# A change to a kernel

A Trainium2 kernel in raw Bass. Each change is traced through the code before it is run; then its result is given, and at the end why.

## The inputs

From the reference program:

~~~python
kernel_name = 'mk_decoder_postln_d2_seqx_r8_7a09f6'
~~~

The reference program's inputs, by name, type and shape:

~~~text
x: float32 [64, 64, 128]
ctx_1024: float32 [64, 64, 128]
mask_BxS2_bk0: bool [64, 64]
L0_attn_w_qkv: float32 [128, 384]
L0_attn_w_proj: float32 [128, 128]
L0_attn_b_proj: float32 [128]
L0_xattn_Wq: float32 [128, 128]
L0_xattn_Wk: float32 [128, 128]
L0_xattn_Wv: float32 [128, 128]
L0_xattn_Wo: float32 [128, 128]
L0_xattn_bo: float32 [128]
L0_ffn_fast_b: float32 [16, 16]
L0_ffn_w_fc: float32 [512, 128]
L0_ffn_w_proj: float32 [128, 512]
L0_ffn_u: float32 [512, 16]
L0_ffn_v: float32 [16, 128]
L0_ffn_gate: float32 []
L1_attn_Wq: float32 [128, 2048]
L1_attn_Wk: float32 [128, 2048]
L1_attn_Wv: float32 [128, 2048]
L1_attn_Wo: float32 [1024, 128]
L1_attn_lq1: float32 [64]
L1_attn_lk1: float32 [64]
L1_attn_lq2: float32 [64]
L1_attn_lk2: float32 [64]
L1_xattn_g1: float32 [128]
L1_xattn_b1: float32 [128]
L1_xattn_g2: float32 [128]
L1_xattn_b2: float32 [128]
L1_xattn_Wq: float32 [128, 1024]
L1_xattn_Wkv: float32 [128, 2048]
L1_xattn_Wout: float32 [1024, 128]
L1_ffn_router_w: float32 [128, 8]
L1_ffn_w1: float32 [8, 128, 512]
L1_ffn_b1: float32 [8, 512]
L1_ffn_w2: float32 [8, 512, 128]
L1_ffn_b2: float32 [8, 128]
~~~

## The kernel

This version passes the check below. Parts that the changes do not touch are left out, as marked.

~~~python
from contextlib import ExitStack
import concourse.bass as bass
from concourse import mybir
F32 = mybir.dt.float32
BF16 = mybir.dt.bfloat16
I32 = mybir.dt.int32
U8 = mybir.dt.uint8
U32 = mybir.dt.uint32
ALU = mybir.AluOpType
ACT = mybir.ActivationFunctionType
AX = mybir.AxisListType
P = 128
B, S, D = 64, 64, 128
NPAIR = B * S // P
H0, HD0 = 16, 8
# ... lines 16 to 21 left out
VW = 2 * HD0 + 2
LAMBDA = 0.8
def wait(eng, sem, count):
    if not isinstance(count, int) or count > 0:
        eng.wait_ge(sem, count)
def bcast_rows(ap, rows=P):
    return bass.AP(ap.tensor, ap.offset, [[0, rows]] + list(ap.ap))
class Core:
    def __init__(self, nc, ctx):
        self.nc, self.ctx, self.sems = nc, ctx, {}
        self.psum = ctx.enter_context(nc.psum_tensor("bank", [P, 8, 512], F32))
        self.bank = [self.psum[:, n, :] for n in range(8)]
        self.ident = self.sb("ident", [P, P], F32)
        self.identb = self.sb("identb", [P, P], BF16)
        self.causal = self.sb("causal", [P, S], BF16)
# ... lines 37 to 39 left out
    def sem(self, name, ctx):
        handle = self.nc.alloc_semaphore(name)
        if ctx not in self.sems:
            self.sems[ctx] = []
            ctx.callback(self.give_back, ctx)
        self.sems[ctx].append(handle)
        return handle
# ... lines 47 to 64 left out
def constants_phase(core, early):
    nc = core.nc
    with ExitStack() as ctx:
# ... lines 68 to 81 left out
        def _(pool):
# ... lines 83 to 85 left out
            for b in range(2):
                half = core.causal[b * S:(b + 1) * S, :]
                pool.wait_ge(chain, 1 + b)
                nc.gpsimd.affine_select(out=half, in_=half, compare_op=ALU.is_ge, fill=NEG, base=0,
                                        pattern=[[-1, S]], channel_multiplier=1).then_inc(chain, 1)
def low_head_phase(core, tag, x_in, kv_in, x_out, loads, transposed, causal, early):
    nc = core.nc
    cross = kv_in is not None
    with ExitStack() as ctx:
        def sb(name, shape, dt=F32):
            return core.sb(f"{tag}_{name}", shape, dt, ctx)
        def sem(name):
            return core.sem(f"{tag}_{name}", ctx)
        wq, wk, wo = sb("wq", [P, P]), sb("wk", [P, P]), sb("wo", [P, P])
        wv = sb("wv", [P, 2, P])
        head_of = sb("head_of", [P, 4])
        bias_rows = loads.tile["bias_rows"]
        low_head_weights(core, tag, loads, transposed, wq, wk, wv, wo, head_of)
        x_t = sb("x_t", [P, 2, 2, P])
        x_res = sb("x_res", [P, 2, P])
        xT = sb("xT", [P, 2, P])
        qT = sb("qT", [P, 2, P])
        kT = sb("kT", [P, 2, P])
        v_blk = sb("v_blk", [P, 2, 2, H0 // 2, VW])
        k_diag = sb("k_diag", [P, 2, 4, P])
        prob = sb("prob", [P, 2, H0, S])
        probT = sb("probT", [P, 8, P])
        row_max = sb("row_max", [P, 2, H0])
        inv_sum = sb("inv_sum", [P, 2, H0])
        o_norm = sb("o_norm", [P, 2, P])
        oT = sb("oT", [P, P])
        z = sb("z", [P, 2, P])
        stats = sb("stats", [P, 2, 6])
# ... lines 119 to 127 stand in the diff
        x_loaded = [sem(f"x_loaded{p}") for p in range(2)]
# ... lines 129 to 135 stand in the diff
        t_done, pT_ready, av_done, onorm_done = sem("t_done"), sem("pT_ready"), sem("av_done"), sem("onorm_done")
        ot_done, oT_ready, out_done = sem("ot_done"), sem("oT_ready"), sem("out_done")
        z_done, stats_done, mv_done, rstd_done, y_done = (sem("z_done"), sem("stats_done"), sem("mv_done"),
                                                          sem("rstd_done"), sem("y_done"))
        veps_done, zb_done, yc_done = sem("veps_done"), sem("zb_done"), sem("yc_done")
        block = ctx.enter_context(nc.Block())
        def slots(eng, slot):
            for i in range(-1, 8):
                slot(i, i // 2, i % 2, lambda j: 0 <= j < NPAIR)
            with eng.Fori(2, NPAIR // 4 - 1) as q:
                for m in range(4):
                    slot(4 * q + m, 2 * q + m // 2, m % 2, lambda j: True)
            for i in range(NPAIR - 4, NPAIR + 3):
                slot(i, i // 2, i % 2, lambda j: 0 <= j < NPAIR)
        def here(on, i, d):
            return on(i + d if isinstance(i, int) else 0)
        @block.sync
        def _(sp):
            def load_x(i, k, par):
                wait(sp, xt_done, i - 1)
                sp.dma_start(x_t[:, par, 0, :], x_in[bass.ds(i, 1), :, :].rearrange("o p d -> p (o d)"))\
                    .then_inc(x_loaded[par], 16)
                if cross:
                    sp.dma_start(x_t[:, par, 1, :], kv_in[bass.ds(i, 1), :, :].rearrange("o p d -> p (o d)"))\
# ... lines 160 to 173 left out
            for par in range(2):
                sp.wait_ge(stored[par], 16 * (NPAIR // 2))
        @block.tensor
        def _(pe):
            def scores(i, par):
                wait(pe, qT_ready, i + 1)
                wait(pe, kd_ready, i + 1)
                wait(pe, sub_done, 2 * i)
                for g in range(4):
                    at = slice(32 * g, 32 * (g + 1))
                    for b in range(2):
                        last = nc.tensor.matmul(
                            ps_s[g][b * S:(b + 1) * S, 0:4 * S].rearrange("p (h t) -> p h t", h=4),
                            qT[at, par, b * S:(b + 1) * S], k_diag[at, par, :, b * S:(b + 1) * S],
                            start=True, stop=not causal)
                    if not causal and g % 2:
                        last.then_inc(s_done, 1)
                if causal:
                    for g in range(4):
                        last = nc.tensor.matmul(ps_s[g][:, 0:4 * S].rearrange("p (h t) -> p h t", h=4), core.identb[:, :],
                                                core.causal[:, None, :].to_broadcast([P, 4, S]), start=False, stop=True)
                        if g % 2:
                            last.then_inc(s_done, 1)
            def slot(i, k, par, on):
                if here(on, i, 1):
                    wait(pe, x_loaded[1 - par], (32 if cross else 16) * (k + par + 1))
                    wait(pe, pT_ready, 2 * i - 2)
                    wait(pe, xT_ready, i + 1)
                    for m in range(2 if cross else 1):
                        last = nc.tensor.transpose(ps_x[:, m * P:(m + 1) * P], x_t[:, 1 - par, m, :], core.ident[:, :])
                    last.then_inc(xt_done, 1)
                if here(on, i, 0):
                    scores(i, par)
                if here(on, i, -2):
                    wait(pe, onorm_done, i - 1)
# ... lines 209 to 236 stand in the diff
                        for b in range(2):
                            last = nc.tensor.matmul(ps_o[b * S:(b + 1) * S, hp, :], probT[:, hp, b * S:(b + 1) * S],
                                                    v_blk[:, 1 - par, b, hp, :], start=True, stop=True)
                    last.then_inc(av_done, 1)
            pe.wait_ge(ones_done, 3)
# ... lines 242 to 251 stand in the diff
                if here(on, i, -2):
                    wait(act, ot_done, i - 1)
# ... lines 254 to 280 stand in the diff
        @block.vector
        def _(dve):
            def shift(i, par, c):
                half = core.psum[:, 4 + 2 * c:6 + 2 * c, 0:4 * S].rearrange("p g (h t) -> p g h t", h=4)
                top = row_max[:, par, 8 * c:8 * c + 8].rearrange("p (g h) -> p g h", g=2)
                wait(dve, s_done, 2 * i + 1 + c)
                nc.vector.tensor_reduce(top, half, AX.X, ALU.max).then_inc(max_done, 1)
                if c == 0:
                    wait(dve, t_done, 2 * i - 2)
                wait(dve, max_done, 2 * i + 1 + c)
                nc.vector.tensor_tensor(prob[:, par, 8 * c:8 * c + 8, :].rearrange("p (g h) t -> p g h t", g=2), half,
                                        top[:, :, :, None].to_broadcast([P, 2, 4, S]), ALU.subtract).then_inc(sub_done, 1)
            def slot(i, k, par, on):
                if here(on, i, -3):
                    wait(dve, stats_done, i - 2)
                if here(on, i, -2):
                    wait(dve, av_done, i - 1)
                    nc.vector.reciprocal(inv_sum[:, par, :].rearrange("p (g o) -> p g o", o=2), ps_o[:, :, 2 * HD0:VW])\
                        .then_inc(inv_done, 1)
                if here(on, i, -3):
                    nc.vector.bn_aggr(mean_var[:, 1 - par, :], stats[:, 1 - par, :]).then_inc(mv_done, 1)
                if here(on, i, -2):
                    wait(dve, ot_done, i - 3)
                    wait(dve, inv_done, i - 1)
                    nc.vector.tensor_tensor(
                        o_norm[:, par, :].rearrange("p (g o e) -> p g o e", g=H0 // 2, o=2),
                        ps_o[:, :, 0:2 * HD0].rearrange("p g (o e) -> p g o e", o=2),
                        inv_sum[:, par, :].rearrange("p (g o) -> p g o", o=2)[:, :, :, None]
                        .to_broadcast([P, H0 // 2, 2, HD0]), ALU.mult).then_inc(onorm_done, 1)
# ... lines 310 to 315 left out
                if here(on, i, -2):
                    wait(dve, zb_done, i - 1)
                    wait(dve, out_done, i - 1)
                    nc.vector.tensor_tensor(z[:, par, :], z[:, par, :], ps_out, ALU.add).then_inc(z_done, 1)
# ... lines 320 to 325 left out
            nc.vector.memset(both[:, :, 2 * HD0:VW], 0.0).then_inc(ones_done, 1)
            dve.wait_ge(ones_done, 1)
            for odd in range(2):
                nc.vector.memset(both[odd * S:(odd + 1) * S, :, 2 * HD0 + odd], 1.0).then_inc(ones_done, 1)
            slots(dve, slot)
        @block.gpsimd
        def _(pool):
            def slot(i, k, par, on):
# ... lines 334 to 338 left out
                if here(on, i, 1):
                    wait(pool, s_done, 2 * i)
                    wait(pool, kT_ready, i + 2)
                    nc.gpsimd.tensor_tensor(k_diag[:, 1 - par, :, :],
                                            kT[:, 1 - par, None, :].to_broadcast([P, 4, P]),
# ... lines 344 to 359 left out
def low_head_weights(core, tag, loads, transposed, wq, wk, wv, wo, head_of):
    nc = core.nc
    with ExitStack() as own:
# ... lines 363 to 369 left out
        def _(pe):
            if transposed:
                pe.wait_ge(loaded, loads.all)
                for n in range(4):
                    last = nc.tensor.transpose(core.bank[0][:, n * P:(n + 1) * P], raw[:, n, :], core.ident[:, :])
                last.then_inc(flat_done, 1)
        @block.vector
        def _(dve):
            nc.vector.memset(wv[:, :, :], 0.0).then_inc(copied, 1)
# ... lines 379 to 383 left out
            src = [core.bank[0][:, n * P:(n + 1) * P] if transposed else raw[:, n, :] for n in range(4)]
            for dst, n in ((wq, 0), (wk, 1), (wo, 3)):
                nc.vector.tensor_copy(dst[:, :], src[n]).then_inc(copied, 1)
            for odd in range(2):
                nc.vector.tensor_copy(
                    wv[:, odd, :].rearrange("p (g o e) -> p g o e", o=2, e=HD0)[:, :, odd, :],
                    src[2].rearrange("p (g o e) -> p g o e", o=2, e=HD0)[:, :, odd, :]).then_inc(copied, 1)
# ... lines 391 to 395 left out
        def _(pool):
            pool.wait_ge(head_done, 1)
            nc.gpsimd.affine_select(out=all_heads[:, :], in_=all_heads[:, :], compare_op=ALU.is_ge, fill=0.0,
                                    base=0, pattern=[[-HD0, H0]], channel_multiplier=1).then_inc(head_done, 1)
            pool.wait_ge(head_done, 2)
            nc.gpsimd.affine_select(out=all_heads[:, :], in_=all_heads[:, :], compare_op=ALU.is_ge, fill=0.0,
                                    base=HD0 - 1, pattern=[[HD0, H0]], channel_multiplier=-1)\
# ... lines 403 to 412 left out
def feed_forward_phase(core, x_in, x_out, loads):
    nc = core.nc
    NT = FF // P
    GP = 2
    NG = NPAIR // GP
    ternary, low_rank = loads
    R = low_rank.tile["fb"].shape[1]
    with ExitStack() as ctx:
        def sb(name, shape, dt=F32):
            return core.sb(f"ffn_{name}", shape, dt, ctx)
        def sem(name):
            return core.sem(f"ffn_{name}", ctx)
        w_hidden, w_out = sb("w_hidden", [P, FF]), sb("w_out", [P, NT, P])
        with ExitStack() as own:
# ... lines 427 to 441 left out
            def _(dve):
# ... lines 443 to 465 left out
                nc.vector.scalar_tensor_tensor(out=w_hidden[:, :], in0=core.bank[3][:, :], scalar=gate_sb[:, :],
# ... lines 467 to 469 left out
            def _(pe):
                pe.wait_ge(lr_loaded, low_rank.all)
                for t in range(NT):
                    nc.tensor.transpose(core.bank[0][0:R, t * P:(t + 1) * P], u_sb[:, t, :], core.ident[:, :])
                nc.tensor.transpose(core.bank[1][0:R, 0:R], fb_sb[:, :], core.ident[0:R, 0:R]).then_inc(ut_done, 1)
                pe.wait_ge(copied, 2)
                nc.tensor.matmul(core.bank[2][0:R, 0:D], fbT[:, :], v_sb[:, :], start=True, stop=True).then_inc(m_done, 1)
                pe.wait_ge(copied, 3)
                nc.tensor.matmul(core.bank[3][:, :], m_sb[:, :], uT[:, :], start=True, stop=True).then_inc(lr_done, 1)
                pe.wait_ge(q, 12)
                for t in range(2 * NT):
                    last = nc.tensor.transpose(core.bank[4 + t // NT][:, t % NT * P:(t % NT + 1) * P], w[:, t, :],
# ... lines 482 to 484 left out
            def _(act):
                act.wait_ge(ut_done, 1)
                nc.scalar.activation(uT[:, :], core.bank[0][0:R, :], ACT.Copy).then_inc(copied, 1)
                nc.scalar.activation(fbT[:, :], core.bank[1][0:R, 0:R], ACT.Copy).then_inc(copied, 1)
                act.wait_ge(m_done, 1)
                nc.scalar.activation(m_sb[:, :], core.bank[2][0:R, 0:D], ACT.Copy).then_inc(copied, 1)
                act.wait_ge(wt_done, 1)
                nc.scalar.activation(above[:, 0:NT, :].rearrange("p t d -> p (t d)"), core.bank[4][:, :], ACT.Copy)\
                    .then_inc(copied, 1)
                nc.scalar.activation(w_out[:, :, :].rearrange("p t d -> p (t d)"), core.bank[5][:, :], ACT.Copy)\
                    .then_inc(copied, 1)
        x = sb("x", [P, 4, GP, P])
        xT = sb("xT", [P, 2, GP * P])
# ... lines 498 to 504 left out
        ps_x, ps_out = core.bank[0], core.bank[1]
        ps_h = [core.bank[2], core.bank[3], core.bank[4], core.bank[5]]
        x_loaded = [sem(f"x_loaded{p}") for p in range(4)]
        stored = [sem(f"stored{p}") for p in range(2)]
        xt_done, xT_ready, h_done, relu_done, sq_done, out_done = (sem("xt_done"), sem("xT_ready"), sem("h_done"),
                                                                   sem("relu_done"), sem("sq_done"), sem("out_done"))
# ... lines 511 to 521 left out
        def here(on, g, d):
            return on(g + d if isinstance(g, int) else 0)
# ... lines 524 to 541 left out
        def _(pe):
            def slot(g, k, m, on):
                if here(on, g, 1):
                    wait(pe, x_loaded[(m + 1) % 4], 16 * (k + 1 + (m + 1) // 4))
                    wait(pe, xT_ready, g + 1)
                    for n in range(GP):
                        last = nc.tensor.transpose(ps_x[:, n * P:(n + 1) * P], x[:, (m + 1) % 4, n, :], core.ident[:, :])
                    last.then_inc(xt_done, 1)
                if here(on, g, 0):
                    wait(pe, xT_ready, g + 1)
                    for t in range(NT):
                        wait(pe, relu_done, NT * (g - 1) + t + 1)
                        nc.tensor.matmul(ps_h[t][:, 0:GP * P], w_hidden[:, t * P:(t + 1) * P], xT[:, m % 2, :],
                                         start=True, stop=True).then_inc(h_done, 1)
                if here(on, g, -1):
                    wait(pe, sq_done, NT * g)
                    wait(pe, z_done, g - 1)
                    for n in range(GP):
                        for t in range(NT):
                            last = nc.tensor.matmul(ps_out[:, n * P:(n + 1) * P], r2[:, (m + 1) % 2, t, n * P:(n + 1) * P],
                                                    w_out[:, t, :], start=(t == 0), stop=(t == NT - 1))
                    last.then_inc(out_done, 1)
            slots(pe, slot)
        @block.scalar
        def _(act):
            def slot(g, k, m, on):
                if here(on, g, 1):
                    wait(act, xt_done, g + 2)
                    wait(act, h_done, NT * g)
                    nc.scalar.activation(xT[:, (m + 1) % 2, :], ps_x[:, 0:GP * P], ACT.Copy).then_inc(xT_ready, 1)
# ... lines 572 to 578 left out
        def _(dve):
            def slot(g, k, m, on):
                if here(on, g, 0):
                    wait(dve, out_done, g - 1)
# ... lines 583 to 586 left out
                if here(on, g, -1):
                    o = (m + 1) % 2
                    wait(dve, out_done, g)
                    nc.vector.tensor_tensor(z[:, o, :, :], x[:, (m + 3) % 4, :, :],
                                            ps_out[:, 0:GP * P].rearrange("p (n d) -> p n d", n=GP), ALU.add)\
# ... lines 592 to 620 left out
class EarlyWeights:
    def __init__(self, core, ctx, tag, pairs_of_heads, w_q, w_k, w_v, w_o):
        self.raw = core.sb(f"{tag}_raw_qkv", [P, 3, pairs_of_heads, P], F32, ctx)
        self.wo = core.sb(f"{tag}_raw_o", [P, H1 // 2, D], F32, ctx)
# ... lines 625 to 627 left out
    def start(self, eng):
        for n, w in enumerate(self.sources[:3]):
            eng.dma_start(self.raw[:, n, :, :].rearrange("p t d -> p (t d)"), w).then_inc(self.loaded[n], 16)
        eng.dma_start(self.wo[:, :, :], self.sources[3].rearrange("(t p) d -> p t d", p=P)).then_inc(self.wo_loaded, 16)
def head_product_weights(core, tag, pairs_of_heads, early, scores_first, w_score, w_vo):
# ... lines 633 to 635 left out
    with ExitStack() as own:
        def sb(name, shape):
            return core.sb(f"{tag}w_{name}", shape, F32, own)
        def sem(name):
            return core.sem(f"{tag}w_{name}", own)
        raw, wo, loaded, wo_loaded = early.raw, early.wo, early.loaded, early.wo_loaded
# ... lines 642 to 647 left out
        def _(pe):
            for n in range(3):
                pe.wait_ge(loaded[n], 16)
                for q in range(NQ):
                    m = n * NQ + q
                    wait(pe, t_copied, m - 3)
                    for t in range(4):
                        last = nc.tensor.transpose(core.bank[m % 4][:, t * P:(t + 1) * P], raw[:, n, 4 * q + t, :],
# ... lines 656 to 659 left out
            for m, (kind, q, par) in enumerate(prods):
                wait(pe, prod_copied, m - 3)
                rows = slice(par * HD1, (par + 1) * HD1)
                for t in range(4):
                    hp = 4 * q + t
                    if kind == "vo":
                        left, right = flat[rows, 2, hp, :], wo[rows, hp % (H1 // 2), :]
# ... lines 667 to 670 left out
                    last = nc.tensor.matmul(core.bank[4 + m % 4][:, t * P:(t + 1) * P], left, right, start=True,
# ... lines 672 to 674 left out
        def _(act):
            for m in range(3 * NQ):
                act.wait_ge(t_done, m + 1)
                nc.scalar.activation(flat[:, m // NQ, m % NQ * 4:m % NQ * 4 + 4, :].rearrange("p t d -> p (t d)"),
                                     core.bank[m % 4][:, :], ACT.Copy).then_inc(t_copied, 1)
        @block.vector
        def _(dve):
            for m, (kind, q, par) in enumerate(prods):
                dve.wait_ge(prod_done, m + 1)
                src = core.bank[4 + m % 4][:, :].rearrange("p (t d) -> p t d", t=4)
                if kind == "score":
                    dst = w_score[:, :, :].rearrange("p (t o) d -> p t o d", o=2)[:, 4 * q:4 * q + 4, par, :]
                    by = float(HD1) ** -0.5
# ... lines 688 to 691 left out
def diff_weights(core, early, w_score, wv2, lam):
    nc = core.nc
    NT, NQ = H1, H1 // 4
    with ExitStack() as own:
        def sb(name, shape):
            return core.sb(f"diffw_{name}", shape, F32, own)
        def sem(name):
            return core.sem(f"diffw_{name}", own)
# ... lines 700 to 714 left out
        def _(pe):
            for m in range(2 * NQ):
# ... lines 717 to 719 left out
                for t in range(4):
                    last = nc.tensor.transpose(core.bank[m % 4][:, t * P:(t + 1) * P], raw[:, n, 4 * q + t, :],
                                               core.ident[:, :])
                last.then_inc(t_done, 1)
            for m in range(2 * NQ):
# ... lines 725 to 728 left out
                for t in range(4):
                    hp = 4 * q + t
                    last = nc.tensor.matmul(core.bank[4 + m % 4][:, t * P:(t + 1) * P], flat[rows, 1, hp, :],
# ... lines 732 to 734 left out
        def _(act):
            for m in range(2 * NQ):
                n, q = m % 2, m // 2
                act.wait_ge(t_done, m + 1)
                nc.scalar.activation(flat[:, n, 4 * q:4 * q + 4, :].rearrange("p t d -> p (t d)"),
                                     core.bank[m % 4][:, :], ACT.Copy).then_inc(t_copied, 1)
            act.wait_ge(lam_dot_done, 1)
            nc.scalar.activation(lam_exp[:, :], lam_dot[:, :], ACT.Exp).then_inc(lam_exp_done, 1)
        @block.vector
        def _(dve):
# ... lines 745 to 749 left out
            for m in range(2 * NQ):
                q, par = m // 2, m % 2
                dve.wait_ge(prod_done, m + 1)
                src = core.bank[4 + m % 4][:, :].rearrange("p (t d) -> p t d", t=4)
                dst = w_score[:, :, :].rearrange("p (t o) d -> p t o d", o=2)[:, 4 * q:4 * q + 4, par, :]
                nc.vector.tensor_scalar(dst, src, float(HD1) ** -0.5, None, ALU.mult).then_inc(prod_copied, 1)
# ... lines 756 to 766 left out
def differential_attention_phase(core, x_in, x_out, cat_out, ctx_in, a, early):
# ... lines 768 to 770 left out
    L = S // 2
    LO, WIDE = HS * L, 3 * HS * L
    with ExitStack() as ctx:
        def sb(name, shape, dt=F32):
            return core.sb(f"diff_{name}", shape, dt, ctx)
        def sem(name):
            return core.sem(f"diff_{name}", ctx)
# ... lines 778 to 780 left out
        wv = [early.raw[:, 2, 0:H1 // 2, :], wv2[:, :, :]]
        wo = early.wo
# ... lines 783 to 786 left out
        xT = sb("xT", [P, P])
        keys = sb("keys", [P, 2, HS, P])
        prob, probT = sb("prob", [P, 2, WIDE]), sb("probT", [P, 2, WIDE])
        mix = sb("mix", [P, 4, HS, 2, L])
        oT = sb("oT", [P, 2, 4, P])
# ... lines 792 to 794 left out
        ring = [core.bank[0], core.bank[1]]
        ps_hi, ps_lo = core.bank[2], core.bank[3]
        ps_mix = core.bank[4:8]
# ... lines 798 to 803 left out
        k_done, k_copied = sem("k_done"), sem("k_copied")
        s_done, max_done, sub_done, exp_done = sem("s_done"), sem("max_done"), sem("sub_done"), sem("exp_done")
# ... lines 806 to 816 left out
        def pairs(eng, pair):
            for i in range(4):
                pair(i, i % 2)
            with eng.Fori(2, NPAIR // 2 - 1) as k:
                pair(2 * k, 0)
                pair(2 * k + 1, 1)
            for i in range(NPAIR - 2, NPAIR + 2):
                pair(i, i % 2)
        def have(i, back=0):
            return not isinstance(i, int) or 0 <= i - back < NPAIR
        def more(i):
            return not isinstance(i, int) or i + 1 < NPAIR
# ... lines 829 to 831 left out
        def _(sp):
            def store_cat(i, at, tile, sem_):
                for b in range(2):
                    sp.dma_start(cat_out[bass.ds(2 * i + b, 1), at:at + S, :].rearrange("o p d -> p (o d)"),
                                 tile[b * S:(b + 1) * S, :]).then_inc(sem_, 16)
            def load_rep(i, par):
                for b in range(2):
                    src = x_in[bass.ds(i, 1), b * S:(b + 1) * S, :].rearrange("o (th p) d -> p (o th) d", p=L)
# ... lines 840 to 842 left out
            def pair(i, par):
# ... lines 844 to 859 left out
                if have(i, 2):
                    sp.wait_ge(lat_done, i - 1)
                    store_cat(i - 2, S, lat, lat_stored)
# ... lines 863 to 867 left out
            sp.wait_ge(y_stored, 16 * NPAIR)
            sp.wait_ge(lat_stored, 32 * NPAIR)
            sp.wait_ge(ctx_stored, 32 * NPAIR)
        @block.tensor
        def _(pe):
# ... lines 873 to 876 left out
            def key_bank(n, d, k, ready, count):
                wait(pe, ready, count)
                for j in range(4):
                    last = nc.tensor.matmul(ring[(k + d) % 2][:, j * P:(j + 1) * P],
                                            w_score[:, H1 * (k // 2) + HS * d + 4 * (k % 2) + j, :], xT[:, :],
                                            start=True, stop=True)
                last.then_inc(k_done, 1)
# ... lines 884 to 895 left out
            def values(n, d):
                pe.wait_ge(mix_act, 2 * (n + 1))
                pe.wait_ge(mix_dve, 2 * (n + 1))
                for t in range(4):
                    for att in range(2):
                        for par in range(2):
                            w = wv[att][:, 4 * d + t, par * HD1:(par + 1) * HD1]
# ... lines 903 to 908 left out
            def scores(n):
                pe.wait_ge(k_copied, 4 * (n + 1))
                wait(pe, sub_done, 2 * n)
                for q in range(4):
                    b, qi = q // 2, q % 2
                    nc.tensor.matmul(ps_hi[L * q:L * (q + 1), :].rearrange("p (h t) -> p h t", h=HS),
                                     xT[:, b * S + L:(b + 1) * S], keys[:, 1 - qi, :, b * S:(b + 1) * S],
                                     start=True, stop=False)
                for q in range(4):
                    b, qi = q // 2, q % 2
                    nc.tensor.matmul(ps_lo[L * q:L * (q + 1), 0:LO].rearrange("p (h t) -> p h t", h=HS),
                                     xT[:, b * S:b * S + L], keys[:, qi, :, b * S:b * S + L],
                                     start=True, stop=False)
                mask = tri[:, None, :].to_broadcast([P, HS, L])
                nc.tensor.matmul(ps_hi[:, :].rearrange("p (h t) -> p h t", h=HS)[:, :, L:S], core.identb[:, :], mask,
# ... lines 924 to 926 left out
            def pair(i, par):
                for d in range(2):
# ... lines 929 to 937 left out
                    if have(i, 1):
                        pe.wait_ge(rep_loaded[1 - par], 32 * (i + par) if isinstance(i, int) else 32 * i + 32 * par)
# ... lines 940 to 955 left out
                    if d == 1 and have(i, 1):
                        pe.wait_ge(o_copied, 2 * i)
                        for t in range(HS):
                            last = nc.tensor.matmul(ring[1][:, 0:D], oT[:, t // 4, t % 4, :], wo[:, t, :],
# ... lines 960 to 966 left out
        def _(act):
            def copy_xT(i):
                act.wait_ge(xt_done, i + 1)
                wait(act, s_done, 4 * i)
                nc.scalar.activation(xT[:, :], ring[0][:, 0:P], ACT.Copy).then_inc(xT_ready, 1)
            def copy_keys(n, d, k):
                act.wait_ge(k_done, 4 * n + k + 1)
                if k == 0:
                    wait(act, s_done, 2 * n)
                nc.scalar.activation(keys[:, k // 2, 4 * (k % 2):4 * (k % 2) + 4, :].rearrange("p h t -> p (h t)"),
                                     ring[(k + d) % 2][:, :], ACT.Copy).then_inc(k_copied, 1)
            def exps(n, d, part):
                act.wait_ge(sub_done, 2 * n + part + 1)
                cols = prob[:, d, LO:WIDE] if part == 0 else prob[:, d, 0:LO]
                nc.scalar.activation(cols, cols, ACT.Exp).then_inc(exp_done, 1)
            def pair(i, par):
                for d in range(2):
# ... lines 984 to 987 left out
                    if done:
                        exps(n - 1, 1 - d, 0)
                    if have(i):
                        copy_keys(n, d, 1)
                    if done:
                        exps(n - 1, 1 - d, 1)
                    if have(i, 1):
                        act.wait_ge(mix_done, n - 1)
                        wait(act, o_done, n - 2)
                        for q in range(2):
                            nc.scalar.activation(mix[:, q % 2::2, :, q // 2, :],
                                                 ps_mix[q][:, :].rearrange("p (f h l) -> p f h l", f=2, h=HS), ACT.Copy)\
# ... lines 1000 to 1003 left out
                    if have(i, 1):
# ... lines 1005 to 1007 left out
                        nc.scalar.activation(oT[:, d, :, :].rearrange("p t e -> p (t e)"), ring[d][:, :], ACT.Copy)\
# ... lines 1009 to 1014 left out
        def _(dve):
# ... lines 1016 to 1020 left out
            def shift(n, d):
# ... lines 1022 to 1027 left out
                nc.vector.tensor_tensor(prob[:, d, LO:WIDE].rearrange("p (th h t) -> p h th t", th=2, h=HS),
                                        hi.rearrange("p h (th t) -> p h th t", th=2),
                                        row_max[:, d, 1, :, None, None].to_broadcast([P, HS, 2, L]), ALU.subtract)\
                    .then_inc(sub_done, 1)
# ... lines 1032 to 1034 left out
                nc.vector.tensor_tensor(prob[:, d, 0:LO].rearrange("p (h t) -> p h t", h=HS), lo,
                                        row_max[:, d, 0, :, None].to_broadcast([P, HS, L]), ALU.subtract)\
                    .then_inc(sub_done, 1)
            def sums(n, d):
                dve.wait_ge(exp_done, 2 * n + 1)
                wait(dve, p_done, 2 * (n - 1))
                nc.vector.tensor_reduce(row_sum[:, d, 1, :],
                                        prob[:, d, LO:WIDE].rearrange("p (th h t) -> p h th t", th=2, h=HS),
                                        AX.XY, ALU.add).then_inc(sum_done, 1)
            def sums_low(n, d):
                dve.wait_ge(exp_done, 2 * n + 2)
                nc.vector.tensor_reduce(row_sum[:, d, 0, :], prob[:, d, 0:LO].rearrange("p (h t) -> p h t", h=HS),
# ... lines 1047 to 1049 left out
            def pair(i, par):
                for d in range(2):
# ... lines 1052 to 1100 left out
                    if done:
                        dve.wait_ge(p_done, 2 * n)
                        wait(dve, mix_done, n - 2)
                        nc.vector.transpose(probT[:, 1 - d, :], prob[:, 1 - d, :]).then_inc(pT_done, 1)
# ... lines 1105 to 1119 left out
        def _(pool):
# ... lines 1121 to 1129 left out
            def normalize(n, d):
                pool.wait_ge(inv_done, n + 1)
                nc.gpsimd.tensor_tensor(prob[:, d, 0:2 * LO].rearrange("p (g t) -> p g t", t=L),
                                        prob[:, d, 0:2 * LO].rearrange("p (g t) -> p g t", t=L),
                                        inv_sum[:, d, :, :].rearrange("p a h -> p (a h)")[:, :, None]
                                        .to_broadcast([P, 2 * HS, L]), ALU.mult).then_inc(p_done, 1)
                nc.gpsimd.tensor_tensor(prob[:, d, 2 * LO:WIDE].rearrange("p (g t) -> p g t", t=L),
                                        prob[:, d, 2 * LO:WIDE].rearrange("p (g t) -> p g t", t=L),
# ... lines 1138 to 1158 left out
def latent_attention_phase(core, x_in, x_out, cat, mask, a, early, route, xe, ye):
    nc = core.nc
    NCH = 4 * NPAIR
    T = 2 * S
    L = S // 2
    with ExitStack() as ctx:
        def sb(name, shape, dt=F32):
            return core.sb(f"lat_{name}", shape, dt, ctx)
        def sem(name):
            return core.sem(f"lat_{name}", ctx)
        w_score, w_vo = sb("w_score", [P, H1, D]), sb("w_vo", [P, 2, H1 // 2, D])
        head_product_weights(core, "lat", H1 // 2, early, "q", w_score, w_vo)
        mask_sb, mask_bias = sb("mask", [P, B, S], U8), sb("mask_bias", [P, B, S], BF16)
# ... lines 1172 to 1174 left out
        query = sb("query", [P, 2, 2, 4, S])
        prob = sb("prob", [P, 2, 4, T])
        probT = sb("probT", [P, 2, 4, 4, T])
        ctxT = sb("ctxT", [P, H1, 2, S])
# ... lines 1179 to 1181 left out
        ps_g, ps_s, ps_x = core.bank[0], [core.bank[2], core.bank[3]], core.bank[1]
        ps_c = core.bank[4:8]
# ... lines 1184 to 1208 left out
        s_done, max_done, exp_done = sem("s_done"), sem("max_done"), sem("exp_done")
# ... lines 1210 to 1214 left out
        def live(i):
            return not isinstance(i, int) or 0 <= i < NPAIR
        def pairs(eng, pair):
            for i in range(4):
                pair(i, i % 2)
            with eng.Fori(2, NPAIR // 2 - 1) as k:
                pair(2 * k, 0)
                pair(2 * k + 1, 1)
            for i in range(NPAIR - 2, NPAIR + 3):
# ... lines 1224 to 1229 left out
        def _(sp):
# ... lines 1231 to 1261 left out
            sp.wait_ge(y_stored, 16 * NPAIR)
            sp.wait_ge(zeroed, 16 * (NZ + 1))
            sp.wait_ge(scattered, 16 * NPAIR)
        @block.tensor
        def _(pe):
            def transpose_cat(i):
                pe.wait_ge(ct_loaded, 16 * (i + 1))
                wait(pe, catT_ready, i)
                for b in range(2):
                    last = nc.tensor.transpose(ps_x[:, b * T:(b + 1) * T], c_t[:, b, :], core.ident[:, :])
# ... lines 1272 to 1293 left out
            def scores(n, i, c, par):
                pe.wait_ge(q_copied, n + 1)
                wait(pe, exp_done, n - 1)
# ... lines 1297 to 1305 left out
            def pair(i, par):
                for c in range(4):
# ... lines 1308 to 1340 left out
                    if c == 0 and live(i - 3):
                        pe.wait_ge(y_done, i - 2)
                        nc.tensor.transpose(ps_x[:, 256:256 + P], y[:, :], core.ident[:, :]).then_inc(yt_done, 1)
# ... lines 1344 to 1351 left out
        def _(act):
# ... lines 1353 to 1357 left out
            def exps(n, q):
                act.wait_ge(max_done, n + 1)
                wait(act, pT_done, n - 1)
                for m in range(4):
                    last = nc.scalar.activation(prob[:, q, m, :], ps_s[q][:, m * T:(m + 1) * T], ACT.Exp,
                                                bias=neg_max[:, q, m:m + 1], accum_out=row_sum[:, q, m:m + 1])
                last.then_inc(exp_done, 1)
            def pair(i, par):
                for c in range(4):
# ... lines 1367 to 1377 left out
                    if c == 3 and live(i - 1):
                        act.wait_ge(c_done, i)
                        wait(act, o_done, i - 1)
                        for r in range(2):
                            nc.scalar.activation(evicted(r), ps_c[r][:, :].rearrange("p (b g s) -> p b g s", b=2, g=8),
                                                 ACT.Copy).then_inc(even_copied, 1)
                    if c == 0 and live(i - 3):
                        act.wait_ge(yt_done, i - 2)
                        wait(act, logits_done, i - 3)
                        nc.scalar.activation(yT[:, :], ps_x[:, 256:256 + P], ACT.Copy).then_inc(yT_ready, 1)
            act.wait_ge(b1_done, 1)
            nc.scalar.activation(route.b1T[:, :], ps_g[:, 0:NB1], ACT.Copy).then_inc(b1_copied, 1)
# ... lines 1390 to 1392 left out
        def _(dve):
# ... lines 1394 to 1426 left out
            def pair(i, par):
                for c in range(4):
# ... lines 1429 to 1432 left out
                    if live(i) if c > 1 else live(i - 1):
# ... lines 1434 to 1436 left out
                        nc.vector.transpose(probT[:, par if c > 1 else 1 - par, (c + 2) % 4, :, :]
                                            .rearrange("p m t -> p (m t)"),
                                            prob[:, q, :, :].rearrange("p m t -> p (m t)")).then_inc(pT_done, 1)
                    if live(i) if c > 0 else live(i - 1):
                        dve.wait_ge(exp_done, n)
# ... lines 1442 to 1474 left out
            nc.vector.memset(dump_step[:, :], float(P)).then_inc(r_const, 1)
# ... lines 1476 to 1525 left out
def moe_experts(core, xe, ye, a, route, gate, src_row):
    nc = core.nc
    NT, NR = FF // P, CAP // P
    with ExitStack() as ctx:
        def sb(name, shape, dt=F32):
            return core.sb(f"exp_{name}", shape, dt, ctx)
        def sem(name):
            return core.sem(f"exp_{name}", ctx)
# ... lines 1534 to 1541 left out
        exp_done, g_steps = sem("exp_done"), sem("gate_steps")
        ps_x, ps_out = core.bank[0], core.bank[1]
# ... lines 1544 to 1548 left out
        rt_done, rT_ready, h_done, relu_done, out_done, o_done, b1_ready = (
            sem("rt_done"), sem("rT_ready"), sem("h_done"), sem("relu_done"), sem("out_done"), sem("o_done"),
# ... lines 1551 to 1560 left out
        def here(on, i, d):
            return on(i + d if isinstance(i, int) else 0)
# ... lines 1563 to 1589 left out
        def _(pe):
            def slot(i, k, par, on):
# ... lines 1592 to 1604 left out
                if here(on, i, -1):
# ... lines 1606 to 1613 left out
                    last.then_inc(out_done, 1)
            slots(pe, slot)
        @block.scalar
        def _(act):
            def slot(i, k, par, on):
                if here(on, i, 1):
                    wait(act, rt_done, i + 2)
                    wait(act, h_done, NT * i)
                    nc.scalar.activation(rT[:, 1 - par, :], ps_x[:, :], ACT.Copy).then_inc(rT_ready, 1)
                if here(on, i, 0):
                    wait(act, out_done, i - 1)
# ... lines 1625 to 1629 left out
            nc.scalar.activation(expo[:, :, :], route.diff[:, :, :], ACT.Exp).then_inc(exp_done, 1)
            slots(act, slot)
        @block.vector
        def _(dve):
            def slot(i, k, par, on):
# ... lines 1635 to 1637 left out
                if here(on, i, -1):
                    wait(dve, out_done, i)
# ... lines 1640 to 1643 left out
            dve.wait_ge(exp_done, 1)
            nc.vector.tensor_reduce(total[:, :], expo[:, :, :], AX.X, ALU.add).then_inc(g_steps, 1)
            nc.vector.tensor_scalar(valid[:, :], route.row[:, :], float(DUMP), None, ALU.is_lt).then_inc(g_steps, 1)
# ... lines 1647 to 1650 left out
            nc.vector.tensor_scalar(total[:, :], route.row[:, :], float(DUMP), None, ALU.min).then_inc(g_steps, 1)
# ... lines 1652 to 1654 left out
def moe_combine(core, x_in, x_out, gate, src_row, ye):
    nc = core.nc
    GP = 4
# ... lines 1658 to 1661 left out
        def sem(name):
            return core.sem(f"comb_{name}", ctx)
# ... lines 1664 to 1735 left out
        core = Core(nc, ctx)
# ... lines 1737 to 1783 left out
~~~

## The check

Each version is built for the chip and then run in the instruction-level simulator with its race detector on. The run must end, and the outputs must be finite and agree with the reference within bounds. A version can fail by a data race, a semaphore race, a deadlock, NaN or inf, wrong values, a read of memory that it has not written, or a refusal by the build. The simulator fills memory that was never written with NaN and refuses most reads of bytes that still belong to an earlier tile.

## Change 1, to the kernel above

~~~diff
--- before.py
+++ after.py
@@ -119,9 +119,9 @@
         mean_var = sb("mean_var", [P, 2, 2])
         rstd = sb("rstd", [P, 2, 1])
         y = sb("y", [P, 2, P])
-        ps_qkv, ps_tail = core.bank[0], core.bank[1]
+        ps_qk, ps_tail = core.bank[0], core.bank[1]
         ps_t = [core.bank[2], core.bank[3]]
-        ps_x = ps_t[1]
+        ps_v, ps_x = ps_t[0], ps_t[1]
         ps_s = [core.bank[4 + g] for g in range(4)]
         ps_o = ps_tail[:, 0:VW * H0 // 2].rearrange("p (g e) -> p g e", e=VW)
         ps_oT, ps_out = ps_tail[:, 2 * P:3 * P], ps_tail[:, 3 * P:4 * P]
@@ -129,7 +129,8 @@
         res_loaded = [sem(f"res_loaded{p}") for p in range(2)]
         stored = [sem(f"stored{p}") for p in range(2)]
         xt_done, xT_ready = sem("xt_done"), sem("xT_ready")
-        qkv_done, qT_ready, kT_ready, v_ready = sem("qkv_done"), sem("qT_ready"), sem("kT_ready"), sem("v_ready")
+        k_done, q_done, v_done = sem("k_done"), sem("q_done"), sem("v_done")
+        qT_ready, kT_ready, v_ready = sem("qT_ready"), sem("kT_ready"), sem("v_ready")
         kd_ready = sem("kd_ready")
         s_done, max_done, sub_done, exp_done = sem("s_done"), sem("max_done"), sem("sub_done"), sem("exp_done")
         inv_done, ones_done = sem("inv_done"), sem("ones_done")
@@ -209,28 +210,31 @@
                     nc.tensor.transpose(ps_oT, o_norm[:, par, :], core.ident[:, :]).then_inc(ot_done, 1)
                 if here(on, i, 1):
                     wait(pe, xT_ready, i + 2)
+                    wait(pe, qT_ready, i + 1)
+                    kv = xT[:, 1 if cross else 0, :]
+                    nc.tensor.matmul(ps_qk[:, P:2 * P], wk[:, :], kv, start=True, stop=True).then_inc(k_done, 1)
+                if here(on, i, -1):
                     wait(pe, v_ready, i + 1)
-                    kv = xT[:, 1 if cross else 0, :]
-                    nc.tensor.matmul(ps_qkv[:, 0:P], wq[:, :], xT[:, 0, :], start=True, stop=True)
-                    nc.tensor.matmul(ps_qkv[:, P:2 * P], wk[:, :], kv, start=True, stop=True)
-                    for b in range(2):
-                        for odd in range(2):
-                            last = nc.tensor.matmul(ps_qkv[odd * S:(odd + 1) * S, (2 + b) * P:(3 + b) * P],
-                                                    kv[:, b * S:(b + 1) * S], wv[:, odd, :], start=True, stop=True)
-                    last.then_inc(qkv_done, 1)
-                if here(on, i, -2):
-                    wait(pe, oT_ready, i - 1)
-                    nc.tensor.matmul(ps_out, oT[:, :], wo[:, :], start=True, stop=True).then_inc(out_done, 1)
-                if here(on, i, -1):
                     for c in range(2):
                         wait(pe, exp_done, 2 * i - 1 + c)
-                        wait(pe, pT_ready, 2 * i - 3 + c)
                         for hp in range(4):
                             src = prob[:, 1 - par, 8 * c + 2 * hp:8 * c + 2 * hp + 2, :].rearrange("p h t -> p (h t)")
                             last = nc.tensor.transpose(ps_t[c][:, hp * P:(hp + 1) * P], src, core.ident[:, :])
                         last.then_inc(t_done, 1)
+                if here(on, i, -2):
+                    wait(pe, oT_ready, i - 1)
+                    nc.tensor.matmul(ps_out, oT[:, :], wo[:, :], start=True, stop=True).then_inc(out_done, 1)
+                if here(on, i, 1):
+                    wait(pe, kT_ready, i + 2)
+                    nc.tensor.matmul(ps_qk[:, 0:P], wq[:, :], xT[:, 0, :], start=True, stop=True).then_inc(q_done, 1)
+                    wait(pe, pT_ready, 2 * i - 1)
+                    for b in range(2):
+                        for odd in range(2):
+                            last = nc.tensor.matmul(ps_v[odd * S:(odd + 1) * S, b * P:(b + 1) * P],
+                                                    kv[:, b * S:(b + 1) * S], wv[:, odd, :], start=True, stop=True)
+                    last.then_inc(v_done, 1)
+                if here(on, i, -1):
                     wait(pe, z_done, i - 1)
-                    wait(pe, v_ready, i)
                     for hp in range(8):
                         if hp % 4 == 0:
                             wait(pe, pT_ready, 2 * i - 1 + hp // 4)
@@ -242,10 +246,14 @@
             slots(pe, slot)
         @block.scalar
         def _(act):
+            def exps(i, par, c):
+                wait(act, sub_done, 2 * i + 1 + c)
+                half = prob[:, par, 8 * c:8 * c + 8, :].rearrange("p h t -> p (h t)")
+                nc.scalar.activation(half, half, ACT.Exp).then_inc(exp_done, 1)
             def slot(i, k, par, on):
                 if here(on, i, 1):
                     wait(act, xt_done, i + 2)
-                    wait(act, qkv_done, i + 1)
+                    wait(act, v_done, i + 1)
                     n = 2 if cross else 1
                     nc.scalar.activation(xT[:, 0:n, :].rearrange("p m t -> p (m t)"), ps_x[:, 0:n * P], ACT.Copy)\
                         .then_inc(xT_ready, 1)
@@ -254,27 +262,29 @@
                     wait(act, out_done, i - 2)
                     nc.scalar.activation(oT[:, :], ps_oT, ACT.Copy).then_inc(oT_ready, 1)
                 if here(on, i, 1):
-                    wait(act, qkv_done, i + 2)
+                    wait(act, k_done, i + 2)
                     wait(act, s_done, 2 * i)
-                    nc.scalar.activation(kT[:, 1 - par, :], ps_qkv[:, P:2 * P], ACT.Copy).then_inc(kT_ready, 1)
-                    nc.scalar.activation(qT[:, 1 - par, :], ps_qkv[:, 0:P], ACT.Copy, scale=float(HD0) ** -0.5)\
-                        .then_inc(qT_ready, 1)
+                    nc.scalar.activation(kT[:, 1 - par, :], ps_qk[:, P:2 * P], ACT.Copy).then_inc(kT_ready, 1)
                 if here(on, i, -1):
                     wait(act, av_done, i - 1)
                     for c in range(2):
                         wait(act, t_done, 2 * i - 1 + c)
                         nc.scalar.activation(probT[:, 4 * c:4 * c + 4, :].rearrange("p h e -> p (h e)"), ps_t[c][:, :],
                                              ACT.Copy).then_inc(pT_ready, 1)
+                if here(on, i, 1):
+                    wait(act, q_done, i + 2)
+                    nc.scalar.activation(qT[:, 1 - par, :], ps_qk[:, 0:P], ACT.Copy, scale=float(HD0) ** -0.5)\
+                        .then_inc(qT_ready, 1)
                 if here(on, i, 0):
-                    for c in range(2):
-                        wait(act, sub_done, 2 * i + 1 + c)
-                        half = prob[:, par, 8 * c:8 * c + 8, :].rearrange("p h t -> p (h t)")
-                        nc.scalar.activation(half, half, ACT.Exp).then_inc(exp_done, 1)
+                    exps(i, par, 0)
                 if here(on, i, 1):
+                    wait(act, v_done, i + 2)
                     wait(act, av_done, i)
                     nc.scalar.activation(v_blk[:, 1 - par, :, :, 0:2 * HD0],
-                                         ps_qkv[:, 2 * P:4 * P].rearrange("p (b g e) -> p b g e", b=2, e=2 * HD0),
+                                         ps_v[:, 0:2 * P].rearrange("p (b g e) -> p b g e", b=2, e=2 * HD0),
                                          ACT.Copy).then_inc(v_ready, 1)
+                if here(on, i, 0):
+                    exps(i, par, 1)
             for weights in early:
                 weights.start(act)
             slots(act, slot)
~~~

### Trace

1. The hunks in order.
 - Names: `ps_qkv` (bank 0) becomes `ps_qk`, and `ps_v = ps_t[0]` (bank 2) is new. `ps_x` stays bank 3.
 - Semaphores: `qkv_done` becomes `k_done`, `q_done`, `v_done`.
 - PE: the K matmul stays early. The prob transposes move before the `ps_out` matmul with `wait(pe, v_ready, i + 1)`, and lose `pT_ready 2*i-3+c`. Q and V matmuls come later, V into bank 2. `wait(pe, v_ready, i)` before AV is removed.
 - ACT: the xT copy waits `v_done`, and the kT copy waits `k_done`. The qT copy moves after the probT copies, and the exps are split around the v_blk copy, which reads `ps_v` after `v_done i+2`.

2. Counts per slot, with NPAIR = 64*64/128 = 32. PE slot i brings `xt_done`, `k_done`, `q_done` and `v_done` to i+2, `s_done` to 2i+2, `t_done` to 2i and `av_done` to i. ACT slot i brings `xT_ready`, `kT_ready`, `qT_ready` and `v_ready` to i+2, and `pT_ready` to 2i. Each group runs only when its `here` holds.

3. Bank 0. Does K of pair i+1 write into the bank of Q of pair i while ACT reads it? `wait(pe, qT_ready, i + 1)` holds K until that copy is done. Q waits `kT_ready, i + 2`, so ACT's K read of the same bank is over. Closed, collision included.

4. Bank 3. `ps_x` of slot i waits `pT_ready 2*i-2` and `xT_ready i+1`. The c=1 prob transposes then need the xT copy finished. The K block, earlier in the slot, waits `xT_ready, i + 2`. The removed `pT_ready` wait (2i-2 for c=1) is covered in slots up to 30 by that first wait. For slots 31 and 32, the previous slot's AV wait `2*(i-1)-1+1 = 2i-2` covers it. Closed.

5. Bank 2. V of slot i waits `pT_ready, 2 * i - 1`, so the c=0 probT copy has read the bank. The next slot's c=0 transposes wait `v_ready i+1`, the copy of V of pair i. In slot 0 the transposes do not run, since `on(-1)` is false. Is V(1) then ordered after the v_blk(0) copy? PE has waited `kT_ready >= 2`, set by an ACT copy issued after v_blk(0). The Trainium skill gives ScalarE a strict FIFO queue, and the passing `last.then_inc(exp_done, 1)` covers four activations with one increment. No conflict shows there.

6. xT and v_blk. xT is overwritten after `v_done i+1`, the last PE reader of the old pair. Per the Trainium skill, matmuls complete in program order, so K and Q are covered too. v_blk[1-par] is rewritten after `av_done i`. qT[1-par] follows kT's `s_done 2*i` in ACT order, after scores(i-1). These close.

7. Order of waits, middle slot i=10. PE: `xT_ready` 12, K, `v_ready` 11 (set in ACT slot 9), `exp_done` 19 and 20, transposes, `oT_ready` 9, out, `kT_ready` 12, Q, `pT_ready` 19, V, `z_done` 9, AV. ACT: xT, oT, kT, probT (`t_done` 19, 20), qT (`q_done` 12), exp(10,0), v_blk (`v_done` 12, `av_done` 10), exp(10,1). ACT's v_blk needs AV of slot 10, which needs `pT_ready` 20, already given earlier by ACT. `z_done` 9 needs `out_done` 9, earlier on PE. No cycle in the printed lines. Part of DVE's slot is left out.

8. First slot i=-1: K needs `xT_ready` 1 and no `qT_ready`. Q needs `kT_ready` 1, and V has a negative `pT_ready` count that `wait` drops. Slot 1 wants `v_ready` 2, given by ACT slot 0. The start runs.

9. Last slots. `for i in range(NPAIR - 4, NPAIR + 3)` runs 28 to 34 with `0 <= j < NPAIR`. The moved wait stands under `if here(on, i, -1)`, so it runs for i = 1 to 32.
 - i=30: v_ready >= 31, given by slot 29.
 - i=31: v_ready >= 32, given by ACT slot 30, the last under `here(on, i, 1)` (pair 31).
 - i=32: `on(31)` is true, so PE executes `wait_ge(v_ready, 33)`.

10. Can 33 be reached? `v_ready` is incremented only by the v_blk copy, under `here(on, i, 1)`, for i = -1 to 30. That is 32 increments, one each. The Fori covers q = 2 to 6, i = 8 to 27, and the leading range covers -1 to 7. So 9 + 20 + 3 (28, 29, 30) = 32. `wait` has no clamp, as it skips only counts of 0 or less. The wait never passes.

11. Was this bound safe before? The old `v_ready, i + 1` stood under `here(on, i, 1)`, reaching at most 31, and the old `v_ready, i` in the AV block reached 32 at i=32. Moving i+1 under the -1 guard makes the target one too many in slot 32 alone. PE then issues no transposes for pair 31, so ACT stops at `t_done` 63 and AV(31) never runs. DVE waits for `av_done` 32 and SP for `stored[par] = 16 * 16`. Nothing frees PE.

12. Weighing. Bank and buffer orders close in steps 3 to 6, the closest being V(1) over V(0) in slot 0. The wait for 33 against a maximum of 32 is certain on every schedule, in the first low-head phase to run. The forecast is a hang in that phase's tail.

Verdict before the run: it deadlocks (chance of passing: 3 in 100).

### Result

The version deadlocked.

~~~text
DeadlockException: Deadlock detected!
simulate(): machine quiescent with 10 timeline(s) still parked — deadlock:
  The program has branches, so an instruction said to be still to come may never run.
  Core 0: PE is stuck at I-1273 (EventSemaphore, just before kernel.py:222): self_v_ready (Sem125) is 32 and must be >= 33. Everything found on this core that adds to it has run; ACT I-1711 (Activation, kernel.py:283) is the last in program order.
  Core 0: PL is stuck at I-2400 (TensorTensor, kernel.py:358): self_veps_done (Sem145) is 30 and must be >= 31. DVE I-2150 (TensorScalarPtr, kernel.py:322) would add 1, but comes 7 instructions after I-2139, where DVE is stuck; 1 more instruction would add to it.
  Core 0: DVE is stuck at I-2139 (TensorTensor, kernel.py:329): self_out_done (Sem139) is 30 and must be >= 31. PE I-1284 (Matmult, kernel.py:226) would add 1, but comes 9 instructions after I-1273, where PE is stuck; 1 more instruction would add to it.
  Core 0: SP is stuck at I-306 (DMACopy, kernel.py:171): self_y_done (Sem144) is 30 and must be >= 31. PL I-2405 (TensorTensor, kernel.py:367) would add 1, but comes 3 instructions after I-2400, where PL is s
~~~

## Trying a fix

Steps 9 and 10 found it: PE stuck at kernel.py:222 with v_ready 32, must be >= 33, is slot 32's moved wait. The other printed stalls follow. The repair must cap the target at NPAIR in integer slots while keeping slot 31's wait for 32.

~~~diff
--- before.py
+++ after.py
@@ -215,5 +215,5 @@
                     nc.tensor.matmul(ps_qk[:, P:2 * P], wk[:, :], kv, start=True, stop=True).then_inc(k_done, 1)
                 if here(on, i, -1):
-                    wait(pe, v_ready, i + 1)
+                    wait(pe, v_ready, min(i + 1, NPAIR) if isinstance(i, int) else i + 1)
                     for c in range(2):
                         wait(pe, exp_done, 2 * i - 1 + c)
~~~

Only slot 32 changes: it asks for 32, which the v_blk copy of pair 31 supplies and slot 31 already awaited. That also covers AV(31). Slots 1 to 31 and the looped slots keep their target, so bank 2 stays protected. The remaining risk is a tail or cross-phase race that the hang hid, since only the first phase nearly finished; the printed bank orders close. Chance of passing: 90 in 100.

The patched version passed the check.

The run confirms that the tail ends and the outputs agree; the patched version was not run on a chip. The patch cures the fault: slot 32 needs the 32nd V copy and no later one. It gives up no part of the change, and it asks for nothing that slot 31 has not already awaited. No other printed place needs mending. The forecast's "only the first phase nearly finished" guesses the order of phases from left-out lines; the message shows only the `self` tag.

## Why change 1 failed

A `wait_ge` above the total of all increments never passes; the rule follows from the code and the message. Before the change V lay in bank 0, so the prob transposes needed no `v_ready` wait. The two old waits had guards that matched their targets.

A chip run was not made, but the unpatched version would hang there too; the Trainium skill's page on debugging hangs lists unsatisfiable semaphore waits as a cause.

The trace in hindsight. Steps 9 and 10 decided it, and the patched version's pass bears them out.

Step 11 has two false statements about the engines that follow. "DVE waits for `av_done` 32" is wrong: in slot 32 DVE needs only `av_done` 31, which is met, and stops at `out_done` 31. "SP for `stored[par] = 16 * 16`" is wrong: SP is stuck earlier, at a DMACopy needing `y_done` 31.

Step 11's "ACT stops at `t_done` 63" fits the code; its entry is not in the printed part of the message.

Step 12's "the first low-head phase to run" rested on left-out lines; the message names only the `self` tag. Step 7 left part of DVE's slot open; the patched version's pass shows no deadlock there in the simulator.

To carry over. When a semaphore wait moves to a pipeline stage whose guard admits a later slot, recompute its target in the last slot and compare it with the total increments, counted under the producer's own guard.
